# A change to a kernel

A Trainium2 kernel in raw Bass. Each change is traced through the code before it is run; then its result is given, and at the end why.

## The inputs

From the reference program:

~~~python
kernel_name = 'mk_adaln_d1_jaxref_r4_20a058'
_drawn_inputs = setup_inputs
def setup_inputs(seed: int=0):
    np.random.seed(seed)
    _w = jnp.asarray
    def _L0_attn_setup():
        import jax, jax.numpy as jnp
        import numpy as np
        EPS = 1e-06
        key = jax.random.key(seed)
        ks = jax.random.split(key, 8)
        B, S, D = (4, 512, 256)
        sc = 1.0 / np.sqrt(D)
        return {'x_seq': jax.random.normal(ks[0], (B, S, D), jnp.float32), 'Wq': jax.random.normal(ks[1], (D, D), jnp.float32) * sc, 'bq': jax.random.normal(ks[2], (D,), jnp.float32) * 0.01, 'Wk': jax.random.normal(ks[3], (D, D), jnp.float32) * sc, 'bk': jax.random.normal(ks[4], (D,), jnp.float32) * 0.01, 'Wv': jax.random.normal(ks[5], (D, D), jnp.float32) * sc, 'bv': jax.random.normal(ks[6], (D,), jnp.float32) * 0.01, 'gamma': jnp.float32(0.9)}
    _L0_attn_in = _L0_attn_setup()
    def _L0_ffn_setup():
        import jax, jax.numpy as jnp
        import numpy as np
        D_MODEL, D_FF, N_EXP = (256, 1024, 8)
        key = jax.random.key(seed)
        ks = jax.random.split(key, 8)
        s = lambda fan_in: 1.0 / np.sqrt(fan_in)
        x = jax.random.normal(ks[0], (4, 512, D_MODEL), dtype=jnp.float32)
        Wr = jax.random.uniform(ks[1], (N_EXP, D_MODEL), jnp.float32, -s(D_MODEL), s(D_MODEL))
        br = jax.random.uniform(ks[2], (N_EXP,), jnp.float32, -s(D_MODEL), s(D_MODEL))
        W1 = jax.random.uniform(ks[3], (N_EXP, D_FF, D_MODEL), jnp.float32, -s(D_MODEL), s(D_MODEL))
        b1 = jax.random.uniform(ks[4], (N_EXP, D_FF), jnp.float32, -s(D_MODEL), s(D_MODEL))
        W2 = jax.random.uniform(ks[5], (N_EXP, D_MODEL, D_FF), jnp.float32, -s(D_FF), s(D_FF))
        b2 = jax.random.uniform(ks[6], (N_EXP, D_MODEL), jnp.float32, -s(D_FF), s(D_FF))
        return {'x': x, 'Wr': Wr, 'br': br, 'W1': W1, 'b1': b1, 'W2': W2, 'b2': b2}
    _L0_ffn_in = _L0_ffn_setup()
    _L0_c = _w((lambda *s: np.random.randn(*s).astype(np.float32) * 0.05)(2, 256))
    _L0_wmod = _w((lambda *s: np.random.randn(*s).astype(np.float32) * 0.05)(256, 6 * 256) * 256 ** (-0.5))
    _d = {'L0_attn_x_seq': _L0_attn_in['x_seq'], 'L0_attn_Wq': _L0_attn_in['Wq'], 'L0_attn_bq': _L0_attn_in['bq'], 'L0_attn_Wk': _L0_attn_in['Wk'], 'L0_attn_bk': _L0_attn_in['bk'], 'L0_attn_Wv': _L0_attn_in['Wv'], 'L0_attn_bv': _L0_attn_in['bv'], 'L0_attn_gamma': _L0_attn_in['gamma'], 'L0_ffn_Wr': _L0_ffn_in['Wr'], 'L0_ffn_br': _L0_ffn_in['br'], 'L0_ffn_W1': _L0_ffn_in['W1'], 'L0_ffn_b1': _L0_ffn_in['b1'], 'L0_ffn_W2': _L0_ffn_in['W2'], 'L0_ffn_b2': _L0_ffn_in['b2'], 'L0_c': _L0_c, 'L0_wmod': _L0_wmod}
    _x0 = _d['L0_attn_x_seq']
    _d['L0_attn_x_seq'] = jax.random.normal(jax.random.fold_in(jax.random.key(seed), 1), (2, 2048, 256), dtype=_x0.dtype)
    del _x0
    return _d
def setup_inputs(seed=0):
    import zlib
    import numpy as np
    out = dict(_drawn_inputs(seed))
    spreads = {}
    factors = {'L0_attn_Wq': 5.674,
     'L0_attn_bq': 8.0,
     'L0_attn_Wk': 4.985,
     'L0_attn_bk': 8.0,
     'L0_attn_bv': 8.0,
     'L0_ffn_br': 3.467,
     'L0_ffn_b1': 8.0,
     'L0_ffn_b2': 8.0}
    for name, (base, spread) in spreads.items():
        noise = np.random.default_rng([zlib.crc32(name.encode()), seed]).standard_normal(out[name].shape)
        drawn = base * np.exp(spread * noise) if base else spread * noise
        out[name] = jnp.asarray(drawn.astype(out[name].dtype))
    for name, factor in factors.items():
        out[name] = (out[name] * factor).astype(out[name].dtype)
    return out
~~~

## The kernel

This version passes the check below. Parts that the changes do not touch are left out, as marked.

~~~python
from contextlib import ExitStack
import numpy as np
import concourse.bass as bass
from concourse import mybir
F32 = mybir.dt.float32
F16 = mybir.dt.float16
I32 = mybir.dt.int32
ALU = mybir.AluOpType
ACT = mybir.ActivationFunctionType
AX_X, AX_XY = mybir.AxisListType.X, mybir.AxisListType.XY
P = 128
B, S, D = 2, 2048, 256
DK = D // P
NE, F = 8, 1024
FK = F // P
NTOK = B * S
NCH = NTOK // P
NT = NCH + NE - 1
DZ = D + 1
LN_EPS, DEN_EPS = 1e-5, 1e-6
INIT = B * (DK + 1) + 3
LOAD, STATS, NORM, XPOSE, PROJ, SCORE, ATTEND, NORM2, XPOSE2, LOGIT = -6, -3, -2, -1, 0, 1, 2, 3, 4, 5
COLS = {}
# ... lines 24 to 28 left out
NCONST = _at
NM = 2 * NE
MW = DK * F
ACT_CHUNKS = 8
TOP = 14
EXPONENT = 0x7F800000
EXP_ONE = 1 << 23
HID_SCALE = 2.0 ** -23
# ... lines 37 to 39 left out
    def put(name, value):
        a, b = COLS[name]
        c[:, a:b] = value
# ... lines 43 to 52 left out
def need(eng, sem, count):
    if isinstance(count, int) and count <= 0:
        return
    eng.wait_ge(sem, count)
def slots(eng, unroll, first, loop, last, slot):
    for k in range(first, loop[0]):
        for u in range(unroll):
            slot(k, u)
    if loop[1] > loop[0]:
        with eng.Fori(loop[0], loop[1], 1) as k:
            for u in range(unroll):
                slot(k, u)
    for k in range(loop[1], last + 1):
        for u in range(unroll):
            slot(k, u)
def item(k, u, lag, unroll, count):
    q, r = divmod(u - lag, unroll)
    g = k + q
    n = g * unroll + r
    if isinstance(n, int) and not 0 <= n < count:
        return None
    return n, g, r
ATT = (B, -3, (4, 13), 18)
ATT_S = (B, -3, (4, 4), 18)
FFN = (4, -1, (2, 9), 9)
MAX, HI, LO = 0, 1, 2
PIECES, STAGES = 4, 4
def build(nc, x, wqkv, bqk, bvb, gamma, wr, brb, w_raw, b1, b2b, c_t, wmod, consts, out):
    rows = nc.dram_tensor("token_rows", [NTOK, 2 * D], F32, kind="Internal").ap()
    mods = nc.dram_tensor("mod_rows", [1, B * 4 * D], F32, kind="Internal").ap()
    with ExitStack() as ctx:
        def sb(name, shape, dt=F32):
            return ctx.enter_context(nc.sbuf_tensor(name, shape, dt))
        def sem(name):
            return ctx.enter_context(nc.semaphore(name))
        bank = {n: ctx.enter_context(nc.psum_tensor(f"ps_{n}", [P, 512], F32))
                for n in ("o", "kv0", "kv1", "qk", "va", "x", "h", "k")}
        w = sb("w", [P, NM + 1, 2, MW], F16)
        w_scale = sb("w_scale", [P, NM])
        w_unscale = sb("w_unscale", [P, NM])
        w_floor = sb("w_floor", [P, NM])
# ... lines 94 to 99 left out
        b1_sb = sb("b1_sb", [P, NE, FK])
# ... lines 101 to 103 left out
        gate_a, shift_b, scale_b, gate_b = (mod_rows_sb[:, :, i, :] for i in range(4))
# ... lines 105 to 107 left out
        slot_token = sb("slot_token", [P, NT], I32)
        slot_late = sb("slot_late", [P, NT])
        slot_early = sb("slot_early", [P, NT])
        tile_matrix = sb("tile_matrix", [P, NT], I32)
        arena = sb("arena", [P, 9216])
        at = [0]
        def cut(*shape):
            n = int(np.prod(shape))
            v = arena[:, at[0]:at[0] + n]
            at[0] += n
            assert at[0] <= 9216, at
            if len(shape) == 2:
                v = v.rearrange("p (a b) -> p a b", a=shape[0])
            if len(shape) == 3:
                v = v.rearrange("p (a b c) -> p a b c", a=shape[0], b=shape[1])
            return v
# ... lines 124 to 133 left out
        xn2 = cut(B, D)
        h2 = cut(B, D)
        h2_t = cut(B, DK, P)
        state = cut(B, DK, DZ + 1)
        small = sb("small", [P, 64])
        st1, st2 = sb("st1", [P, B, 6]), sb("st2", [P, B, 6])
        mv1, mv2 = sb("mv1", [P, B, 2]), sb("mv2", [P, B, 2])
        rs1, rs2 = sb("rs1", [P, B, 4]), sb("rs2", [P, B, 4])
        den = sb("den", [P, B, 2])
        attended = sb("attended", [P, B, D])
        att_end = at[0]
        at[0] = 0
        tok = cut(4, 2 * D)
        hid = cut(FK, P)
        done_rows = cut(2, D)
        gate_now = cut(4, D)
        gate_part = cut(2, 2, D)
        tok_s = cut(2, DK * P)
        hid_s = cut(2, FK * P)
        b1_now = cut(4, FK)
        assert at[0] <= 9216
        idx_in = sb("idx_in", [P, 4], I32)
        idx_out = sb("idx_out", [P, 2], I32)
        tok_parts = tok_s.bitcast(F16).rearrange("p r (i k t) -> p r i k t", i=2, k=DK)
        hid_parts = hid_s.bitcast(F16).rearrange("p r (i f t) -> p r i f t", i=2, f=FK)
        w1_now = w[:, NM]
        scale_now = sb("scale_now", [P, 4, 2])
        spare = w[:, 10:13].rearrange("p m i c -> p (m i c)").bitcast(F32)
        wmod_sb = spare[:, 0:DK * 6 * D].rearrange("p (k m) -> p k m", k=DK)
        _o = DK * 6 * D
        c_sb = spare[:, _o:_o + 4].rearrange("p (k b) -> p k b", k=DK)
        c_exp = spare[:, _o + 4:_o + 8].rearrange("p (k b) -> p k b", k=DK)
        c_silu = spare[:, _o + 8:_o + 12].rearrange("p (k b) -> p k b", k=DK)
        sign_sb = spare[0:B, _o + 16:_o + 16 + D]
        mag_sb = spare[0:B, _o + 16 + D:_o + 16 + 2 * D]
        raw_sb = spare[0:B, _o + 16 + 2 * D:_o + 16 + 3 * D]
        mod2_sb = spare[0:B, _o + 16 + 3 * D:_o + 16 + 7 * D]
        raw_w = w[:].rearrange("p m i c -> p m (i c)").bitcast(F32)
        gamma_sb, fixed = small[:, 0:1], small[:, 8:11]
# ... lines 173 to 177 left out
        hid_unit, y_unit = small[:, 44:45], small[:, 45:46]
# ... lines 179 to 181 left out
        def con(name):
            a, b = COLS[name]
            return cst[:, a:b]
# ... lines 185 to 195 left out
        (s_wmaxh, s_wboth, s_wmax, s_wbits, s_wscale, s_whi, s_wlo) = map(sem, (
            "w_max_halves", "w_max_lane", "w_max_all", "w_scale_step", "w_scale_ready", "w_hi_ready", "w_lo_ready"))
        s_ready = sem("tile_constants_all_ready")
        s_w1 = sem("w1_half_copied")
        s_gpart, s_gate = sem("gate_part_ready"), sem("gate_ready")
# ... lines 201 to 209 left out
        (s_st1, s_mv1, s_rs1s, s_rs1, s_xn1, s_xt, s_ht) = map(sem, (
            "stats1", "mean_var1", "rstd1_step", "rstd1", "xn1_ready", "x_transposed", "h_t_ready"))
        (s_qkp, s_vp, s_q, s_k, s_qg, s_v) = map(sem, (
            "qk_projected", "v_projected", "q_ready", "k_ready", "qg_ready", "v_ready"))
        (s_kx, s_kg, s_sc, s_att) = map(sem, ("k_transposed", "kg_ready", "scores_done", "att_ready"))
        (s_o, s_kv, s_state, s_den, s_rden, s_atn, s_x1) = map(sem, (
            "attended_done", "kv_done", "state_ready", "den_ready", "rden_ready", "attended_ready", "x1_ready"))
        (s_st2, s_mv2, s_rs2s, s_rs2, s_xn2, s_h2s, s_h2) = map(sem, (
            "stats2", "mean_var2", "rstd2_step", "rstd2", "xn2_ready", "h2_step", "h2_ready"))
        (s_h2x, s_h2t, s_lg, s_lgr) = map(sem, ("h2_transposed", "h2_t_ready", "logits_done", "logits_ready"))
        s_sx = [sem(f"x1_stored_{b}") for b in range(B)]
        s_sh = [sem(f"h2_stored_{b}") for b in range(B)]
        s_route, s_chosen, s_rank, s_bits, s_ids, s_routed = map(sem, (
            "route_step", "chosen_ready", "ranks_done", "slots_hot", "ids_done", "routed"))
        s_in = [sem(f"tokens_gathered_{r}") for r in range(4)]
        s_out = [sem(f"rows_scattered_{r}") for r in range(2)]
        (s_idx, s_prep, s_preps, s_tx, s_tt, s_hp, s_ha, s_hd, s_hx, s_hta, s_htd, s_y, s_ys, s_done) = map(sem, (
            "index_copied", "tile_constants_ready", "tile_constants_step", "tokens_transposed", "tok_t_ready",
            "hidden_done", "hidden_ready_act", "hidden_ready_dve", "hidden_transposed", "hid_t_ready_act",
            "hid_t_ready_dve", "y_done", "y_step", "rows_done"))
        scratch = arena[:, 4 * 2 * D:9216]
        chosen16 = scratch[:, 384:512].bitcast(F16)
        top, best = scratch[:, 0:NCH], scratch[:, 320:320 + NCH]
        hot = scratch[:, 64:64 + NCH * NE].rearrange("p (n e) -> p n e", e=NE)
        chosen_ne = chosen16.rearrange("p (e n) -> p n e", e=NE)
        minus_slot = scratch[:, 3392 + NCH * NT // 2:3392 + NCH * NT // 2 + NCH]
        distance = scratch[:, 6144:7168].rearrange("p (n s) -> p n s", s=P)
        in_tile = scratch[:, 2112:2112 + NCH * NT].bitcast(F16).rearrange("p (n i t) -> p n i t", i=2, t=NT)
        hot_tile = scratch[:, 3392:3392 + NCH * NT // 2].bitcast(F16).rearrange("p (n t) -> p n t", t=NT)
        in_slot = scratch[:, 4096:4096 + NCH * P // 2].bitcast(F16).rearrange("p (n s) -> p n s", s=P)
        block = ctx.enter_context(nc.Block())
        def att_item(k, u, lag):
            return item(k, u, lag, B, NCH)
        def ffn_item(k, u, lag):
            return item(k, u, lag, FFN[0], NT)
        def alone(eng, *waits):
            for w, c in waits:
                need(eng, w, c)
                eng.sem_inc(s_marks, 1)
        def matrix_at(k, lag):
            m = k - lag
            return m if not isinstance(m, int) or 0 <= m < NM else None
        def landing(m):
            return (m + STAGES - 1 - (NM - 1) % STAGES) % STAGES + NM + 1 - STAGES
        def piece(v, i):
            return v[:, i * (MW // PIECES):(i + 1) * (MW // PIECES)]
        def raw_piece(m, i):
            return piece(raw_w[:, bass.ds(landing(m), 1), :].rearrange("p a c -> p (a c)"), i)
        def part_piece(m, part, i):
            return piece(w[:, bass.ds(m, 1), part, :].rearrange("p a c -> p (a c)"), i)
        def load_matrix(eng, m):
            alone(eng, (s_wraw, 16 * m), (s_wlo, m - STAGES + 1))
            eng.dma_start(raw_w[:, bass.ds(landing(m), 1), :].rearrange("p a c -> p (a c)"),
                          w_raw[bass.ds(m, 1)].rearrange("a p c -> p (a c)")).then_inc(s_wraw, 16)
        def token_row(g, r):
            return r * S + g * P
        @block.sync
        def _(sp):
            sp.dma_start(c_sb, c_t).then_inc(s_c, 16)
            def slot(k, u):
                if it := att_item(k, u, LOAD):
                    n, g, r = it
                    alone(sp, (s_x[r], g * 16), (s_x1, n - 7))
                    sp.dma_start(x_sb[:, r, bass.ds(g % 4, 1), :].rearrange("p a d -> p (a d)"),
                                 x[bass.ds(token_row(g, r), P), :]).then_inc(s_x[r], 16)
                    if isinstance(n, int) and n == 0:
                        sp.dma_start(cst[:], consts).then_inc(s_const, 16)
                    if isinstance(n, int) and n == 1:
                        sp.dma_start(wqkv_sb[:], wqkv).then_inc(s_wqkv, 16)
                        sp.dma_start(bqk_sb[:], bqk).then_inc(s_wqkv, 16)
                        sp.dma_start(bv_sb[:], bvb).then_inc(s_misc, 16)
                        sp.dma_start(wr_sb[:], wr).then_inc(s_misc, 16)
                        sp.dma_start(br_sb[:], brb).then_inc(s_misc, 16)
                        sp.dma_start(b1_sb[:], b1).then_inc(s_misc, 16)
                if u == 1 and isinstance(k, int) and -2 <= k < STAGES - 2:
                    load_matrix(sp, k + 2)
                if u == 0 and (not isinstance(k, int) or STAGES - 1 <= k < NM - 1):
                    load_matrix(sp, k + 1)
                if it := att_item(k, u, ATTEND):
                    n, g, r = it
                    alone(sp, (s_sx[r], g * 16), (s_x1, n + 1))
                    sp.dma_start(rows[bass.ds(token_row(g, r), P), 0:D], x1_sb[:, r, :]).then_inc(s_sx[r], 16)
                if isinstance(k, int) and k in (-1, 0) and u == 1:
                    i, (a, b) = k + 2, ((0, D), (D, 4 * D))[k + 1]
                    sp.wait_ge(s_modb_ready, i)
                    if i == 2:
                        sp.wait_ge(s_modl, 16)
                    sp.dma_start(mods.rearrange("a (b m) -> (a b) m", b=B)[:, a:b], mod2_sb[:, a:b]).then_inc(s_modd, 16)
                    sp.wait_ge(s_modd, 16 * i)
                    sp.dma_start(mod_rows_sb[:].rearrange("p b m d -> p b (m d)")[:, :, a:b],
                                 mods.rearrange("a (b m) -> a b m", b=B)[:, :, a:b].to_broadcast([P, B, b - a])
                                 ).then_inc(s_modl, 16)
                if isinstance(k, int) and (k, u) == (1, 0):
                    sp.dma_start(b2_sb[:], b2b).then_inc(s_b2, 16)
                if it := att_item(k, u, NORM2):
                    n, g, r = it
                    alone(sp, (s_sh[r], g * 16), (s_h2, n + 1))
                    sp.dma_start(rows[bass.ds(token_row(g, r), P), D:2 * D], h2[:, r, :]).then_inc(s_sh[r], 16)
            slots(sp, *ATT, slot)
        @block.gpsimd
        def _(pool):
            for b in range(B):
                for k in range(DK):
                    pool.memset(state[:, b, k, :], 0.0).then_inc(s_init, 1)
                pool.memset(v_ext[:, b, D:DZ], 1.0).then_inc(s_init, 1)
            def inverse_deviation(n, r, s_mv, mv, rs, s_step, s_free, s_ready):
                pool.wait_ge(s_mv, n + 1)
                need(pool, s_free, n - 1)
                pool.tensor_tensor(rs[:, r, 0:1], mv[:, r, 1:2], fixed[:, 1:2], ALU.add).then_inc(s_step, 1)
                pool.wait_ge(s_step, 3 * n + 1)
                pool.tensor_tensor(rs[:, r, 1:2], rs[:, r, 0:1], fixed[:, 0:1], ALU.pow).then_inc(s_step, 1)
                pool.wait_ge(s_step, 3 * n + 2)
                pool.tensor_tensor(rs[:, r, 3:4], mv[:, r, 0:1], rs[:, r, 1:2], ALU.mult).then_inc(s_step, 1)
                pool.wait_ge(s_step, 3 * n + 3)
                pool.tensor_tensor(rs[:, r, 2:3], rs[:, r, 3:4], fixed[:, 2:3], ALU.mult).then_inc(s_ready, 1)
            for i, value in enumerate((-0.5, LN_EPS, -1.0)):
                pool.memset(fixed[:, i:i + 1], value).then_inc(s_init, 1)
            pool.wait_ge(s_init, INIT)
            def slot(k, u):
                if it := att_item(k, u, NORM):
                    n, g, r = it
                    inverse_deviation(n, r, s_mv1, mv1, rs1, s_rs1s, s_xn1, s_rs1)
                if it := att_item(k, u, NORM2):
                    n, g, r = it
                    inverse_deviation(n, r, s_mv2, mv2, rs2, s_rs2s, s_xn2, s_rs2)
                    if isinstance(n, int) and n == 0:
                        pool.wait_ge(s_modl, 32)
                    pool.wait_ge(s_xn2, n + 1)
                    need(pool, s_h2x, n - 1)
                    need(pool, s_sh[r], 16 * g)
                    pool.tensor_tensor(xn2[:, r, :], xn2[:, r, :], scale_b[:, r, :], ALU.mult).then_inc(s_h2s, 1)
                    pool.wait_ge(s_h2s, n + 1)
                    pool.tensor_tensor(h2[:, r, :], xn2[:, r, :], shift_b[:, r, :], ALU.add).then_inc(s_h2, 1)
                if isinstance(k, int) and (k, u) == (1, 0):
                    pool.wait_ge(s_bound, 1)
                    pool.partition_all_reduce(b1_all, b1_max, P, bass.bass_isa.ReduceOp.max).then_inc(s_bmax, 1)
                    pool.wait_ge(s_xmost, 1)
                    pool.partition_all_reduce(x_all, x_most[:, 0:2], P, bass.bass_isa.ReduceOp.max).then_inc(s_xall, 1)
                if u == 0 and (m := matrix_at(k, MAX + 1)) is not None:
                    alone(pool, (s_wboth, m + 1))
                    pool.partition_all_reduce(all_max, lane_max, P, bass.bass_isa.ReduceOp.max).then_inc(s_wmax, 1)
                if it := att_item(k, u, PROJ):
                    n, g, r = it
                    if isinstance(n, int) and n == 0:
                        pool.wait_ge(s_decay, 1)
                    pool.wait_ge(s_q, n + 1)
                    need(pool, s_o, n - 1)
                    pool.tensor_tensor(qg_t[:, r], q_t[:, r],
                                       power[:].unsqueeze(1).to_broadcast([P, DK, P]),
                                       ALU.mult).then_inc(s_qg, 1)
            slots(pool, *ATT, slot)
            for b in range(B):
                pool.wait_ge(s_sx[b], 16 * (NCH // B))
                pool.wait_ge(s_sh[b], 16 * (NCH // B))
            pool.wait_ge(s_x1, NCH)
            pool.memset(tok, 0.0).then_inc(s_idx, 1)
            pool.wait_ge(s_hot, 1)
            pool.tensor_tensor(in_tile[:, :, 0, :], hot_tile, con("chunk_less").unsqueeze(2).to_broadcast([P, NCH, NT]),
                               ALU.mult).then_inc(s_numbers, 1)
            pool.wait_ge(s_idx, 1)
            pool.wait_ge(s_tokens, 1)
            def slot(k, u):
                if it := ffn_item(k, u, -1):
                    n, g, r = it
                    pool.wait_ge(s_gpart, n + 1)
                    need(pool, s_done, n - 3)
                    pool.tensor_tensor(gate_now[:, r, :], gate_part[:, r % 2, 0, :], gate_part[:, r % 2, 1, :],
                                       ALU.add).then_inc(s_gate, 1)
                if it := ffn_item(k, u, 1):
                    n, g, r = it
                    landed = 16 * (2 * g + r // 2)
                    need(pool, s_out[r % 2], landed)
                    pool.tensor_copy(idx_out[:, r % 2:r % 2 + 1], slot_token[:, bass.ds(n, 1)]).then_inc(s_preps, 1)
                    pool.wait_ge(s_ys, 2 * n + 2)
                    pool.tensor_tensor(done_rows[:, r % 2, :], done_rows[:, r % 2, :], tok[:, r, 0:D],
                                       ALU.add).then_inc(s_done, 1)
                    alone(pool, (s_preps, n + 1), (s_done, n + 1))
                    pool.indirect_dma_start(out, bass.IndirectOffsetOnAxis(idx_out[:, r % 2:r % 2 + 1], 0),
                                            done_rows[:, r % 2, :], None, bounds_check=NTOK - 1,
                                            oob_is_err=False).then_inc(s_out[r % 2], 16)
                if it := ffn_item(k, u, -3):
                    n, g, r = it
                    need(pool, s_done, n - 3)
                    pool.tensor_copy(idx_in[:, r:r + 1], slot_token[:, bass.ds(n, 1)]).then_inc(s_idx, 1)
                    alone(pool, (s_idx, n + 2), (s_in[r], 16 * g))
                    pool.indirect_dma_start(tok[:, r, :], None, rows,
                                            bass.IndirectOffsetOnAxis(idx_in[:, r:r + 1], 0),
                                            bounds_check=NTOK - 1, oob_is_err=False).then_inc(s_in[r], 16)
                    if isinstance(n, int) and n == 0:
                        pool.wait_ge(s_routed, 1)
                    m = pool.value_load(tile_matrix[0:1, bass.ds(n, 1)], min_val=0, max_val=NM - 2)
                    b1_of = b1_sb[:].rearrange("p e (a f) -> p (e a) f", a=2)[:, bass.ds(m, 2), :]
                    pool.tensor_tensor(b1_now[:, r, :], b1_of.rearrange("p a f -> p (a f)"),
                                       w_scale[:, bass.ds(m, 1)].to_broadcast([P, FK]), ALU.mult).then_inc(s_prep, 1)
                    pool.tensor_tensor(scale_now[:, r, 0:1], w_unscale[:, bass.ds(m, 1)],
                                       w_unscale[:, bass.ds(m + 1, 1)], ALU.mult).then_inc(s_prep, 1)
                    pool.wait_ge(s_prep, 2 * n + 2)
                    pool.tensor_tensor(b1_now[:, r, :], b1_now[:, r, :], hid_unit.to_broadcast([P, FK]), ALU.mult)
                    pool.tensor_tensor(scale_now[:, r, 1:2], scale_now[:, r, 0:1], y_unit,
                                       ALU.mult).then_inc(s_ready, 1)
            slots(pool, *FFN, slot)
            for r in range(2):
                pool.wait_ge(s_out[r], 16 * ((NT + 1 - r) // 2))
        @block.scalar
        def _(act):
            act.dma_start(gamma_sb, gamma).then_inc(s_gamma, 16)
            for i, (a, b) in enumerate(((0, 2 * D), (2 * D, 3 * D), (3 * D, 6 * D))):
                act.dma_start(wmod_sb[:, :, a:b], wmod[:, :, a:b]).then_inc(s_cmod[i], 16)
            act.wait_ge(s_c, 16)
            act.activation(c_exp, c_sb, ACT.Exp, scale=-1.0).then_inc(s_cexp, 1)
            def hi_piece(k, u, j):
                if (m := matrix_at(k, HI + 1 - u)) is not None:
                    i = 2 * (1 - u) + j
                    if i == 0:
                        act.wait_ge(s_wscale, m + 1)
                        if isinstance(m, int) and m > NM - STAGES:
                            act.wait_ge(s_wlo, m)
                    act.activation(part_piece(m, 0, i), raw_piece(m, i), ACT.Copy,
                                   scale=w_scale[:, bass.ds(m, 1)]).then_inc(s_whi, 1)
            def slot(k, u):
                if it := att_item(k, u, SCORE):
                    n, g, r = it
                    act.wait_ge(s_kx, n + 1)
                    need(act, s_kv, n - 1)
                    act.activation(kg[:, r, :], bank["k"][:, 0:D], ACT.Copy,
                                   scale=decay[:, P - 1:P]).then_inc(s_kg, 1)
                if it := att_item(k, u, NORM2):
                    n, g, r = it
                    act.wait_ge(s_rs2, n + 1)
                    need(act, s_h2, n - 1)
                    act.activation(xn2[:, r, :], x1_sb[:, r, :], ACT.Identity, bias=rs2[:, r, 2:3],
                                   scale=rs2[:, r, 1:2]).then_inc(s_xn2, 1)
                if it := att_item(k, u, PROJ):
                    n, g, r = it
                    act.wait_ge(s_qkp, n + 1)
                    need(act, s_sc, n - 1)
                    need(act, s_qg, n - 1)
                    for h in range(DK):
                        last = act.activation(q_t[:, r, h, :], bank["qk"][:, h * P:(h + 1) * P], ACT.Relu,
                                              bias=bqk_sb[:, 0, h:h + 1])
                    last.then_inc(s_q, 1)
                    for h in range(DK):
                        last = act.activation(k_t[:, r, h, :], bank["qk"][:, D + h * P:D + (h + 1) * P], ACT.Relu,
                                              bias=bqk_sb[:, 1, h:h + 1])
                    last.then_inc(s_k, 1)
                if it := att_item(k, u, XPOSE2):
                    n, g, r = it
                    act.wait_ge(s_h2x, n + 1)
                    need(act, s_lg, n - 1)
                    act.activation(h2_t[:, r], bank["h"][:, 0:D].rearrange("p (k t) -> p k t", k=DK),
                                   ACT.Copy).then_inc(s_h2t, 1)
                hi_piece(k, u, 0)
                if it := att_item(k, u, XPOSE):
                    n, g, r = it
                    act.wait_ge(s_xt, n + 1)
                    if isinstance(n, int) and n == 0:
                        act.wait_ge(s_modt_ready, 1)
                    need(act, s_vp, n - 1)
                    for h in range(DK):
                        last = act.activation(h_t[:, r, h, :], bank["x"][:, h * P:(h + 1) * P], ACT.Identity,
                                              bias=mod_t[:, h, r:r + 1], scale=mod_t[:, DK + h, r:r + 1])
                    last.then_inc(s_ht, 1)
                if it := att_item(k, u, NORM):
                    n, g, r = it
                    act.wait_ge(s_rs1, n + 1)
                    need(act, s_xt, n - 1)
                    act.activation(xn1[:, r, :], x_sb[:, r, bass.ds(g % 4, 1), :].rearrange("p a d -> p (a d)"),
                                   ACT.Identity, bias=rs1[:, r, 2:3], scale=rs1[:, r, 1:2]).then_inc(s_xn1, 1)
                hi_piece(k, u, 1)
            slots(act, *ATT, slot)
            act.wait_ge(s_minus, 1)
            for i in range(ACT_CHUNKS):
                n = NCH - ACT_CHUNKS + i
                last = act.activation(distance[:, i, :], con("slot_no"), ACT.Abs, bias=minus_slot[:, n:n + 1])
            last.then_inc(s_distance, 1)
            act.wait_ge(s_distance, 1)
            act.activation(in_slot[:, NCH - ACT_CHUNKS:NCH, :], distance, ACT.Relu, bias=con("ones")[:, 0:1],
                           scale=-1.0).then_inc(s_act_bits, 1)
            act.wait_ge(s_idx, 1)
            def hidden(n, r, h):
                act.wait_ge(s_hp, 2 * n + h + 1)
                act.wait_ge(s_ready, n + 1)
                need(act, s_hlo, 2 * n + h - 1)
                for f in range(4 * h, 4 * h + 4):
                    last = act.activation(hid[:, f, :], bank[("qk", "va")[h]][:, (f % 4) * P:(f % 4 + 1) * P],
                                          ACT.Relu, bias=b1_now[:, r, f:f + 1], scale=HID_SCALE)
                last.then_inc(s_ha, 1)
            def hidden_hi(n, r, h):
                act.wait_ge(s_ha, 2 * n + h + 1)
                need(act, s_y, n - 1)
                act.activation(hid_parts[:, r % 2, 0, 4 * h:4 * h + 4, :], hid[:, 4 * h:4 * h + 4, :],
                               ACT.Copy).then_inc(s_hhi, 1)
            def slot(k, u):
                if it := ffn_item(k, u, -1):
                    n, g, r = it
                    if isinstance(n, int) and n == 0:
                        act.wait_ge(s_routed, 1)
                    need(act, s_gate, n - 1)
                    act.activation(gate_part[:, r % 2, 0, :], gate_b[:, 0, :], ACT.Copy,
                                   scale=slot_early[:, bass.ds(n, 1)])
                    act.activation(gate_part[:, r % 2, 1, :], gate_b[:, 1, :], ACT.Copy,
                                   scale=slot_late[:, bass.ds(n, 1)]).then_inc(s_gpart, 1)
                if it := ffn_item(k, u, 0):
                    hidden(it[0], it[2], 0)
                    hidden_hi(it[0], it[2], 0)
                if it := ffn_item(k, u, -1):
                    n, g, r = it
                    act.wait_ge(s_tx, n + 1)
                    need(act, s_hp, 2 * (n - 1))
                    act.activation(tok_parts[:, r % 2, 0], bank["h"][:, 0:D].rearrange("p (k t) -> p k t", k=DK),
                                   ACT.Copy, scale=x_scale).then_inc(s_thi, 1)
                if it := ffn_item(k, u, 0):
                    hidden(it[0], it[2], 1)
                    hidden_hi(it[0], it[2], 1)
            slots(act, *FFN, slot)
        @block.vector
        def _(dve):
            steps = [0]
            def step(ins):
                steps[0] += 1
                ins.then_inc(s_setup, 1)
                dve.wait_ge(s_setup, steps[0])
# ... lines 532 to 545 left out
            def first_stats(k, u):
                if it := att_item(k, u, STATS):
                    n, g, r = it
                    dve.wait_ge(s_x[r], 16 * (g + 1))
                    dve.bn_stats(st1[:, r, :], x_sb[:, r, g % 4, :]).then_inc(s_st1, 1)
# ... lines 551 to 556 left out
            def mod_widths():
# ... lines 558 to 560 left out
                dve.tensor_scalar(mod_t[:, DK:2 * DK, :], m[:, DK:2 * DK, :], 1.0, None,
                                  ALU.add).then_inc(s_modt_ready, 1)
            def gate(to, src):
                step(dve.tensor_copy(raw_sb, src))
# ... lines 565 to 568 left out
            def first_gate():
                dve.wait_ge(s_modb, 1)
                gate(mod2_sb[:, 0:D], bank["o"][0:B, 0:D]).then_inc(s_modb_ready, 1)
                dve.wait_ge(s_modb_ready, 1)
# ... lines 573 to 582 left out
            def b1_bound():
                dve.wait_ge(s_misc, 64)
                dve.tensor_reduce(b1_max, b1_sb[:], AX_X, ALU.max, apply_absolute_value=True).then_inc(s_bound, 1)
            def scale_of(largest, scale, unscale, s_step, base, s_to):
                dve.tensor_scalar(bits.bitcast(I32), largest.bitcast(I32), EXPONENT, None,
                                  ALU.bitwise_and).then_inc(s_step, 1)
# ... lines 589 to 591 left out
                dve.tensor_scalar(unscale.bitcast(I32), bits.bitcast(I32), float(-TOP * EXP_ONE), None,
                                  ALU.add).then_inc(s_to, 1)
            def token_scale():
                dve.wait_ge(s_xall, 1)
# ... lines 596 to 606 left out
            def consts16():
                dve.tensor_copy(c16[:, 0:P], con("before"))
                dve.tensor_copy(c16[:, P:2 * P], con("ones"))
                step(dve.tensor_copy(c16[:, 2 * P:3 * P + NT], cst[:, COLS["slot_no"][0]:COLS["tile_no"][1]]))
# ... lines 611 to 632 left out
            def hop(ins):
                hops[0] += 1
                ins.then_inc(s_route, 1)
                dve.wait_ge(s_route, hops[0])
            def choose(a, b):
# ... lines 638 to 645 left out
                return dve.tensor_tensor(chosen_ne[:, a:b], hot[:, a:b], best[:, a:b].unsqueeze(2).to_broadcast(shape),
                                         ALU.is_equal)
            def slot(k, u):
                attend, score = att_item(k, u, ATTEND), att_item(k, u, SCORE)
                if attend:
# ... lines 651 to 653 left out
                    dve.wait_ge(s_o, n + 1)
                    dve.tensor_scalar(den[:, r, 0:1], bank["o"][:, D:DZ], DEN_EPS, None, ALU.add).then_inc(s_den, 1)
                first_stats(k, u)
                if attend:
# ... lines 658 to 670 left out
                if attend:
# ... lines 672 to 675 left out
                    dve.tensor_tensor(x1_sb[:, r, :], attended[:, r, :], x_sb[:, r, g % 4, :],
                                      ALU.add).then_inc(s_x1, 1)
                    dve.wait_ge(s_kv, n + 1)
                    for h in range(DK):
# ... lines 680 to 690 left out
                if it := att_item(k, u, LOGIT):
# ... lines 692 to 694 left out
                    dve.wait_ge(s_lg, n + 1)
                    dve.tensor_tensor(logits[:, n, :], bank["h"][:, D:D + NE], br_sb[:], ALU.add).then_inc(s_lgr, 1)
                if it := att_item(k, u, PROJ):
                    n, g, r = it
# ... lines 699 to 701 left out
                    need(dve, s_kv, n - 1)
                    dve.tensor_tensor(v_ext[:, r, 0:D], bank["va"][:, 0:D], bv_sb[:], ALU.add).then_inc(s_v, 1)
                lo_piece(k, u, 1)
                if (k, u) == (1, 0):
# ... lines 706 to 766 left out
            dve.tensor_tensor(hot_tile, pos_tile.unsqueeze(2).to_broadcast([P, NCH, NT]),
                              con("tile_no").unsqueeze(1).to_broadcast([P, NCH, NT]), ALU.is_equal).then_inc(s_hot, 1)
            dve.tensor_scalar(minus_slot, pos_slot_i, -1.0, None, ALU.mult).then_inc(s_minus, 1)
            hop(dve.tensor_copy(pos_slot, pos_slot_i))
# ... lines 771 to 782 left out
            hop(dve.tensor_tensor(token_f, token_f, bank["x"][:, NT:2 * NT], ALU.add))
            dve.tensor_copy(slot_token[:], token_f).then_inc(s_tokens, 1)
            dve.tensor_scalar(slot_late[:], token_f, float(S), None, ALU.is_ge)
            dve.tensor_scalar(slot_early[:], token_f, float(S), None, ALU.is_lt).then_inc(s_routed, 1)
            dve.wait_ge(s_idx, 1)
            dve.wait_ge(s_b2, 16)
            def hidden_lo(n, r, h):
                dve.wait_ge(s_hhi, 2 * n + h + 1)
                dve.tensor_tensor(hid_parts[:, r % 2, 1, 4 * h:4 * h + 4, :], hid[:, 4 * h:4 * h + 4, :],
                                  hid_parts[:, r % 2, 0, 4 * h:4 * h + 4, :], ALU.subtract).then_inc(s_hlo, 1)
            def last_tile(it):
                return isinstance(it[0], int) and it[0] == NT - 1
            def copy_w1(m, n, i):
                if i == 1:
                    need(dve, s_hp, 2 * n)
                of = w[:, bass.ds(m, 1)].rearrange("p a i (h f) -> p (a i h) f", h=DK)
                now = w1_now.rearrange("p i (h f) -> p (i h) f", h=DK)
                dve.tensor_copy(now[:, :, i * F // 2:(i + 1) * F // 2],
                                of[:, :, i * F // 2:(i + 1) * F // 2]).then_inc(s_w1, 1)
            def slot(k, u):
                if it := ffn_item(k, u, -1):
                    alone(dve, (s_hp, 2 * it[0] - 1))
                    m = dve.value_load(tile_matrix[0:1, bass.ds(it[0], 1)], min_val=0, max_val=NM - 2)
                    copy_w1(m, it[0], 0)
                    if cur := ffn_item(k, u, 0):
                        hidden_lo(cur[0], cur[2], 0)
                    copy_w1(m, it[0], 1)
                    n, g, r = it
                    dve.wait_ge(s_thi, n + 1)
                    dve.scalar_tensor_tensor(tok_parts[:, r % 2, 1],
                                             bank["h"][:, 0:D].rearrange("p (k t) -> p k t", k=DK), x_scale,
                                             tok_parts[:, r % 2, 0], ALU.mult, ALU.subtract).then_inc(s_tlo, 1)
                if it := ffn_item(k, u, 0):
                    if last_tile(it):
                        hidden_lo(it[0], it[2], 0)
                    hidden_lo(it[0], it[2], 1)
                if it := ffn_item(k, u, 1):
                    n, g, r = it
                    alone(dve, (s_out[r % 2], 16 * (2 * g + r // 2)), (s_y, n + 1))
                    m = dve.value_load(tile_matrix[0:1, bass.ds(n, 1)], min_val=0, max_val=NM - 2)
                    b2_of = b2_sb[:].rearrange("p e (a d) -> p (e a) d", a=2)[:, bass.ds(m, 2), :]
                    dve.scalar_tensor_tensor(done_rows[:, r % 2, :], bank["o"][:, 0:D], scale_now[:, r, 1:2],
                                             b2_of.rearrange("p a d -> p (a d)"), ALU.mult, ALU.add).then_inc(s_ys, 1)
                    dve.wait_ge(s_gate, n + 1)
                    dve.wait_ge(s_ys, 2 * n + 1)
                    dve.tensor_tensor(done_rows[:, r % 2, :], done_rows[:, r % 2, :], gate_now[:, r, :],
                                      ALU.mult).then_inc(s_ys, 1)
            slots(dve, *FFN, slot)
        @block.tensor
        def _(pe):
            pe.wait_ge(s_csilu, 1)
            pe.wait_ge(s_cmod[0], 16)
            for m in range(2 * DK):
                for k in range(DK):
                    last = pe.matmul(bank["k"][:, m * B:(m + 1) * B], wmod_sb[:, k, m * P:(m + 1) * P],
                                     c_silu[:, k, :], start=(k == 0), stop=(k == DK - 1))
            last.then_inc(s_modt, 1)
            def mod_rows(name, a, b):
# ... lines 841 to 843 left out
                return last
            def slot(k, u):
                if it := att_item(k, u, ATTEND):
                    n, g, r = it
# ... lines 848 to 942 left out
            last.then_inc(s_ids, 1)
            pe.wait_ge(s_routed, 1)
            pe.wait_ge(s_wlo, NM)
            parts = ((0, 0), (0, 1), (1, 0))
            def slot(k, u):
                if it := ffn_item(k, u, 0):
                    n, g, r = it
                    pe.wait_ge(s_tlo, n + 1)
                    for i, name in enumerate(("qk", "va")):
                        pe.wait_ge(s_w1, 2 * n + i + 1)
                        need(pe, s_ha, 2 * n + i - 1)
                        for f in range(4 * i, 4 * i + 4):
                            for q, (a, b) in enumerate(parts):
                                for h in range(DK):
                                    at_w = h * F + f * P
                                    last = pe.matmul(bank[name][:, (f % 4) * P:(f % 4 + 1) * P],
                                                     w1_now[:, a, at_w:at_w + P], tok_parts[:, r % 2, b, h, :],
                                                     start=(q == 0 and h == 0), stop=(q == 2 and h == DK - 1))
                        last.then_inc(s_hp, 1)
                if it := ffn_item(k, u, -1):
                    n, g, r = it
                    pe.wait_ge(s_in[r], 16 * (g + 1))
                    need(pe, s_tlo, n)
                    for h in range(DK):
                        last = pe.transpose(bank["h"][:, h * P:(h + 1) * P],
                                            tok[:, r, D + h * P:D + (h + 1) * P], ident)
                    last.then_inc(s_tx, 1)
                if it := ffn_item(k, u, 1):
                    n, g, r = it
                    m = pe.value_load(tile_matrix[0:1, bass.ds(n, 1)], min_val=0, max_val=NM - 2)
                    pe.wait_ge(s_hlo, 2 * n + 2)
                    need(pe, s_ys, 2 * n - 1)
                    for f in range(FK):
                        for q, (a, b) in enumerate(parts):
                            last = pe.matmul(bank["o"][:, 0:D], hid_parts[:, r % 2, b, f, :],
                                             w[:, bass.ds(m + 1, 1), a, f * D:(f + 1) * D].rearrange("p a d -> p (a d)"),
                                             start=(f == 0 and q == 0), stop=(f == FK - 1 and q == 2))
                    last.then_inc(s_y, 1)
            slots(pe, *FFN, slot)
def kernel(L0_attn_x_seq, L0_attn_Wq, L0_attn_bq, L0_attn_Wk, L0_attn_bk, L0_attn_Wv, L0_attn_bv, L0_attn_gamma,
# ... lines 983 to 985 left out
    def by_width(a):
        a = np.asarray(a)
        return np.moveaxis(a.reshape(*a.shape[:-1], -1, P), -1, 0)
    def rows_of(a, shape):
        return np.broadcast_to(np.asarray(a).reshape(1, -1), (P, int(np.prod(shape)))).reshape(P, *shape)
# ... lines 991 to 1012 left out
    for name, a in laid.items():
        a = np.ascontiguousarray(a)
        arrays[f"in_{name}"] = a
        args.append(nc.dram_tensor(f"in_{name}", a.shape, mybir.dt.from_np(a.dtype), kind="ExternalInput").ap())
    args.append(nc.dram_tensor("out_rows", (NTOK, D), F32, kind="ExternalOutput").ap())
# ... lines 1018 to 1021 left out
~~~

## The check

Each version is built for the chip and then run in the instruction-level simulator with its race detector on. The run must end, and the outputs must be finite and agree with the reference within bounds. A version can fail by a data race, a semaphore race, a deadlock, NaN or inf, wrong values, a read of memory that it has not written, or a refusal by the build. The simulator fills memory that was never written with NaN and refuses most reads of bytes that still belong to an earlier tile. The race detector takes semaphore waits and drains, with what follows from them, as order. Queue order serves between TensorE's matmuls and transposes, except in the row-tile case below; on another engine it does not order a compute instruction's write after an earlier compute instruction's read, whatever the distance. It also counts as data races, when nothing orders them, two engines on one PSUM bank and 32-partition quadrant, reads included; two matmuls from different row tiles of one tiling mode into one bank and quadrant; and two Pool instructions in which different Q7 cores both read or both write the same 16 partitions, the cores being counted from each operand's start partition. A wait on an engine's compute instruction covers its earlier compute instructions. Most reads of SBUF or PSUM bytes last written under another tensor's name are refused, padding included.

## Change 1, to the kernel above

~~~diff
--- before.py
+++ after.py
@@ -75,6 +75,7 @@
 ATT = (B, -3, (4, 13), 18)
 ATT_S = (B, -3, (4, 4), 18)
 FFN = (4, -1, (2, 9), 9)
+FFN_S = (4, -1, (2, 2), 9)
 MAX, HI, LO = 0, 1, 2
 PIECES, STAGES = 4, 4
 def build(nc, x, wqkv, bqk, bvb, gamma, wr, brb, w_raw, b1, b2b, c_t, wmod, consts, out):
@@ -145,19 +146,17 @@
         at[0] = 0
         tok = cut(4, 2 * D)
         hid = cut(FK, P)
-        done_rows = cut(2, D)
+        done_rows = cut(4, D)
         gate_now = cut(4, D)
-        gate_part = cut(2, 2, D)
+        gate_part = cut(2, D)
         tok_s = cut(2, DK * P)
         hid_s = cut(2, FK * P)
-        b1_now = cut(4, FK)
+        consts_now = cut(4, FK + 2)
         assert at[0] <= 9216
-        idx_in = sb("idx_in", [P, 4], I32)
-        idx_out = sb("idx_out", [P, 2], I32)
+        tile_consts = sb("tile_consts", [P, NE, FK + 2])
         tok_parts = tok_s.bitcast(F16).rearrange("p r (i k t) -> p r i k t", i=2, k=DK)
         hid_parts = hid_s.bitcast(F16).rearrange("p r (i f t) -> p r i f t", i=2, f=FK)
         w1_now = w[:, NM]
-        scale_now = sb("scale_now", [P, 4, 2])
         spare = w[:, 10:13].rearrange("p m i c -> p (m i c)").bitcast(F32)
         wmod_sb = spare[:, 0:DK * 6 * D].rearrange("p (k m) -> p k m", k=DK)
         _o = DK * 6 * D
@@ -222,9 +221,9 @@
         s_route, s_chosen, s_rank, s_bits, s_ids, s_routed = map(sem, (
             "route_step", "chosen_ready", "ranks_done", "slots_hot", "ids_done", "routed"))
         s_in = [sem(f"tokens_gathered_{r}") for r in range(4)]
-        s_out = [sem(f"rows_scattered_{r}") for r in range(2)]
-        (s_idx, s_prep, s_preps, s_tx, s_tt, s_hp, s_ha, s_hd, s_hx, s_hta, s_htd, s_y, s_ys, s_done) = map(sem, (
-            "index_copied", "tile_constants_ready", "tile_constants_step", "tokens_transposed", "tok_t_ready",
+        s_out = [sem(f"rows_scattered_{r}") for r in range(4)]
+        (s_idx, s_prep, s_tx, s_tt, s_hp, s_ha, s_hd, s_hx, s_hta, s_htd, s_y, s_ys, s_done) = map(sem, (
+            "tokens_cleared", "tile_constants_step", "tokens_transposed", "tok_t_ready",
             "hidden_done", "hidden_ready_act", "hidden_ready_dve", "hidden_transposed", "hid_t_ready_act",
             "hid_t_ready_dve", "y_done", "y_step", "rows_done"))
         scratch = arena[:, 4 * 2 * D:9216]
@@ -367,49 +366,49 @@
             pool.tensor_tensor(in_tile[:, :, 0, :], hot_tile, con("chunk_less").unsqueeze(2).to_broadcast([P, NCH, NT]),
                                ALU.mult).then_inc(s_numbers, 1)
             pool.wait_ge(s_idx, 1)
+            pool.wait_ge(s_wscale, NM)
+            of_scale = w_scale[:].rearrange("p (e a) -> p e a", a=2)
+            of_unscale = w_unscale[:].rearrange("p (e a) -> p e a", a=2)
+            pool.tensor_tensor(tile_consts[:, :, 0:FK], b1_sb[:], of_scale[:, :, 0:1].to_broadcast([P, NE, FK]),
+                               ALU.mult).then_inc(s_prep, 1)
+            pool.tensor_tensor(tile_consts[:, :, FK:FK + 1], of_unscale[:, :, 0:1], of_unscale[:, :, 1:2],
+                               ALU.mult).then_inc(s_prep, 1)
+            pool.wait_ge(s_prep, 2)
+            pool.tensor_tensor(tile_consts[:, :, 0:FK], tile_consts[:, :, 0:FK],
+                               hid_unit.unsqueeze(2).to_broadcast([P, NE, FK]), ALU.mult).then_inc(s_prep, 1)
+            pool.tensor_tensor(tile_consts[:, :, FK:FK + 1], tile_consts[:, :, FK:FK + 1],
+                               y_unit.unsqueeze(2).to_broadcast([P, NE, 1]), ALU.mult).then_inc(s_prep, 1)
+            pool.wait_ge(s_prep, 4)
             pool.wait_ge(s_tokens, 1)
             def slot(k, u):
-                if it := ffn_item(k, u, -1):
-                    n, g, r = it
-                    pool.wait_ge(s_gpart, n + 1)
+                done, ahead = ffn_item(k, u, 1), ffn_item(k, u, -3)
+                if done:
+                    n, g, r = done
+                    pool.wait_ge(s_ys, 2 * n + 2)
+                    pool.tensor_tensor(done_rows[:, r, :], done_rows[:, r, :], tok[:, r, 0:D],
+                                       ALU.add).then_inc(s_done, 1)
+                if ahead:
+                    n, g, r = ahead
+                    if n == 0:
+                        pool.wait_ge(s_routed, 1)
+                    m = pool.value_load(tile_matrix[0:1, n:n + 1], min_val=0, max_val=NM - 2)
+                    consts_of = tile_consts[:].rearrange("p e (a f) -> p (e a) f", a=2)[:, bass.ds(m, 2), :]
                     need(pool, s_done, n - 3)
-                    pool.tensor_tensor(gate_now[:, r, :], gate_part[:, r % 2, 0, :], gate_part[:, r % 2, 1, :],
-                                       ALU.add).then_inc(s_gate, 1)
-                if it := ffn_item(k, u, 1):
-                    n, g, r = it
-                    landed = 16 * (2 * g + r // 2)
-                    need(pool, s_out[r % 2], landed)
-                    pool.tensor_copy(idx_out[:, r % 2:r % 2 + 1], slot_token[:, bass.ds(n, 1)]).then_inc(s_preps, 1)
-                    pool.wait_ge(s_ys, 2 * n + 2)
-                    pool.tensor_tensor(done_rows[:, r % 2, :], done_rows[:, r % 2, :], tok[:, r, 0:D],
-                                       ALU.add).then_inc(s_done, 1)
-                    alone(pool, (s_preps, n + 1), (s_done, n + 1))
-                    pool.indirect_dma_start(out, bass.IndirectOffsetOnAxis(idx_out[:, r % 2:r % 2 + 1], 0),
-                                            done_rows[:, r % 2, :], None, bounds_check=NTOK - 1,
-                                            oob_is_err=False).then_inc(s_out[r % 2], 16)
-                if it := ffn_item(k, u, -3):
-                    n, g, r = it
-                    need(pool, s_done, n - 3)
-                    pool.tensor_copy(idx_in[:, r:r + 1], slot_token[:, bass.ds(n, 1)]).then_inc(s_idx, 1)
-                    alone(pool, (s_idx, n + 2), (s_in[r], 16 * g))
+                    pool.tensor_copy(consts_now[:, r, :], consts_of.rearrange("p a f -> p (a f)")).then_inc(s_ready, 1)
+                    need(pool, s_in[r], 16 * g)
                     pool.indirect_dma_start(tok[:, r, :], None, rows,
-                                            bass.IndirectOffsetOnAxis(idx_in[:, r:r + 1], 0),
+                                            bass.IndirectOffsetOnAxis(slot_token[:, n:n + 1], 0),
                                             bounds_check=NTOK - 1, oob_is_err=False).then_inc(s_in[r], 16)
-                    if isinstance(n, int) and n == 0:
-                        pool.wait_ge(s_routed, 1)
-                    m = pool.value_load(tile_matrix[0:1, bass.ds(n, 1)], min_val=0, max_val=NM - 2)
-                    b1_of = b1_sb[:].rearrange("p e (a f) -> p (e a) f", a=2)[:, bass.ds(m, 2), :]
-                    pool.tensor_tensor(b1_now[:, r, :], b1_of.rearrange("p a f -> p (a f)"),
-                                       w_scale[:, bass.ds(m, 1)].to_broadcast([P, FK]), ALU.mult).then_inc(s_prep, 1)
-                    pool.tensor_tensor(scale_now[:, r, 0:1], w_unscale[:, bass.ds(m, 1)],
-                                       w_unscale[:, bass.ds(m + 1, 1)], ALU.mult).then_inc(s_prep, 1)
-                    pool.wait_ge(s_prep, 2 * n + 2)
-                    pool.tensor_tensor(b1_now[:, r, :], b1_now[:, r, :], hid_unit.to_broadcast([P, FK]), ALU.mult)
-                    pool.tensor_tensor(scale_now[:, r, 1:2], scale_now[:, r, 0:1], y_unit,
-                                       ALU.mult).then_inc(s_ready, 1)
-            slots(pool, *FFN, slot)
-            for r in range(2):
-                pool.wait_ge(s_out[r], 16 * ((NT + 1 - r) // 2))
+                if done:
+                    n, g, r = done
+                    pool.wait_ge(s_done, n + 1)
+                    need(pool, s_out[r], 16 * g)
+                    pool.indirect_dma_start(out, bass.IndirectOffsetOnAxis(slot_token[:, n:n + 1], 0),
+                                            done_rows[:, r, :], None, bounds_check=NTOK - 1,
+                                            oob_is_err=False).then_inc(s_out[r], 16)
+            slots(pool, *FFN_S, slot)
+            for r in range(4):
+                pool.wait_ge(s_out[r], 16 * ((NT + 3 - r) // 4))
         @block.scalar
         def _(act):
             act.dma_start(gamma_sb, gamma).then_inc(s_gamma, 16)
@@ -492,7 +491,7 @@
                 need(act, s_hlo, 2 * n + h - 1)
                 for f in range(4 * h, 4 * h + 4):
                     last = act.activation(hid[:, f, :], bank[("qk", "va")[h]][:, (f % 4) * P:(f % 4 + 1) * P],
-                                          ACT.Relu, bias=b1_now[:, r, f:f + 1], scale=HID_SCALE)
+                                          ACT.Relu, bias=consts_now[:, r, f:f + 1], scale=HID_SCALE)
                 last.then_inc(s_ha, 1)
             def hidden_hi(n, r, h):
                 act.wait_ge(s_ha, 2 * n + h + 1)
@@ -505,10 +504,8 @@
                     if isinstance(n, int) and n == 0:
                         act.wait_ge(s_routed, 1)
                     need(act, s_gate, n - 1)
-                    act.activation(gate_part[:, r % 2, 0, :], gate_b[:, 0, :], ACT.Copy,
-                                   scale=slot_early[:, bass.ds(n, 1)])
-                    act.activation(gate_part[:, r % 2, 1, :], gate_b[:, 1, :], ACT.Copy,
-                                   scale=slot_late[:, bass.ds(n, 1)]).then_inc(s_gpart, 1)
+                    act.activation(gate_part[:, r % 2, :], gate_b[:, 0, :], ACT.Copy,
+                                   scale=slot_early[:, bass.ds(n, 1)]).then_inc(s_gpart, 1)
                 if it := ffn_item(k, u, 0):
                     hidden(it[0], it[2], 0)
                     hidden_hi(it[0], it[2], 0)
@@ -804,6 +801,9 @@
                     alone(dve, (s_hp, 2 * it[0] - 1))
                     m = dve.value_load(tile_matrix[0:1, bass.ds(it[0], 1)], min_val=0, max_val=NM - 2)
                     copy_w1(m, it[0], 0)
+                    dve.wait_ge(s_gpart, it[0] + 1)
+                    dve.scalar_tensor_tensor(gate_now[:, it[2], :], gate_b[:, 1, :], slot_late[:, bass.ds(it[0], 1)],
+                                             gate_part[:, it[2] % 2, :], ALU.mult, ALU.add).then_inc(s_gate, 1)
                     if cur := ffn_item(k, u, 0):
                         hidden_lo(cur[0], cur[2], 0)
                     copy_w1(m, it[0], 1)
@@ -818,14 +818,14 @@
                     hidden_lo(it[0], it[2], 1)
                 if it := ffn_item(k, u, 1):
                     n, g, r = it
-                    alone(dve, (s_out[r % 2], 16 * (2 * g + r // 2)), (s_y, n + 1))
+                    alone(dve, (s_out[r], 16 * g), (s_y, n + 1))
                     m = dve.value_load(tile_matrix[0:1, bass.ds(n, 1)], min_val=0, max_val=NM - 2)
                     b2_of = b2_sb[:].rearrange("p e (a d) -> p (e a) d", a=2)[:, bass.ds(m, 2), :]
-                    dve.scalar_tensor_tensor(done_rows[:, r % 2, :], bank["o"][:, 0:D], scale_now[:, r, 1:2],
+                    dve.scalar_tensor_tensor(done_rows[:, r, :], bank["o"][:, 0:D], consts_now[:, r, FK:FK + 1],
                                              b2_of.rearrange("p a d -> p (a d)"), ALU.mult, ALU.add).then_inc(s_ys, 1)
                     dve.wait_ge(s_gate, n + 1)
                     dve.wait_ge(s_ys, 2 * n + 1)
-                    dve.tensor_tensor(done_rows[:, r % 2, :], done_rows[:, r % 2, :], gate_now[:, r, :],
+                    dve.tensor_tensor(done_rows[:, r, :], done_rows[:, r, :], gate_now[:, r, :],
                                       ALU.mult).then_inc(s_ys, 1)
             slots(dve, *FFN, slot)
         @block.tensor
~~~

### Trace

1. The diff, hunk by hunk.
   - `FFN_S = (4, -1, (2, 2), 9)` is a new schedule tuple for Pool.
   - `done_rows` goes from two slots to four, and `gate_part` shrinks to `[2, D]`. `b1_now` becomes `consts_now = cut(4, FK + 2)`. `idx_in`, `idx_out` and `scale_now` go, and `tile_consts` `[P, NE, FK + 2]` arrives.
   - `s_out` has four semaphores, and `s_preps` is gone.
   - Pool forms `tile_consts` once, then copies one expert's record per tile. Its indirect DMAs take offsets straight from `slot_token`.
   - ACT uses `consts_now` as bias and writes only the early gate part.
   - DVE makes `gate_now`, waits on `s_out[r]`, and reads its scale at `consts_now[:, r, FK:FK + 1]`.

2. Schedule. With loop `(2, 2)`, `slots` runs `range(-1, 2)`, no `Fori`, then `range(2, 10)`. That gives t = -4 to 39, all Python integers. Lag -3 gives n = t + 3: n = 0 at k = -1, u = 1, and n = 38 at t = 35. Lag 1 gives n = t - 1, with n = 38 at t = 39. The plain slices `n:n+1` therefore have integer bounds. All 39 tiles are gathered and scattered.

3. Final waits. `16 * ((NT + 3 - r) // 4)` with NT = 39 gives 10, 10, 10, 9 scatters. Tiles 3, 7, ..., 35 are nine, so r = 3 matches. The new name list has 13 targets and 13 strings. `s_idx` now counts only the memset, and each printed wait on it is for 1.

4. Arena, in fp32 columns: `tok` 0–2048, `hid` –3072, `done_rows` –4096, `gate_now` –5120, `gate_part` –5632, `tok_s` –6144, `hid_s` –8192, `consts_now` –8232. That is below 9216. Could `consts_now` overwrite live scratch? `scratch` begins at 2048, so 8192 is the start of `distance`. Pool first copies there after `pool.wait_ge(s_routed, 1)` at n = 0. `s_routed` follows the DVE code that consumes the PE results, so the routing work is past. `gate_now` covers part of `in_tile`. DVE's first write there follows `s_gpart`, which ACT gives only after waiting for `s_routed`. That orders the write.

5. Is `gate_now[:, r]` overwritten early now that DVE is its writer? At slot t DVE writes n = t + 1, whose previous reader is the multiply of tile t - 3. At slot t - 1 DVE waited for `s_ys` at 2(t - 2) + 1 = 2t - 3. The multiply of tile t - 3 brings `s_ys` to 2t - 4. For t = 10 these are 17 and 16, so the reader has finished. The later read of `gate_now` waits for `s_gate` at n + 1. `gate_part` n is written after `s_gate` reaches n - 1, which means tile n - 2 in that slot has been read.

6. `done_rows` at n = 9: r = 1, g = 2. DVE waits for `s_out[1]` at 32, which is the scatters of tiles 1 and 5. Pool adds after `s_ys` 20, then waits for `s_done` 10 before its scatter. The Trainium skill says the full increment of 16 means that a DMA's data has landed, and each slot has its own semaphore, so no partial count of another transfer is accepted.

7. Could the new order deadlock? At slot t Pool first waits for `s_ys` 2t, from DVE at slot t. DVE needs `s_y` t from PE at slot t. Before that PE needs the gather of tile t + 1, which Pool issued at slot t - 2. ACT at slot t needs `s_ready` t + 1, issued by Pool at slot t - 3. DVE at slot t waits for `s_gpart` t + 2. ACT issues that first in its slot, after `s_gate` reaches t, and DVE gave that in slot t - 1. No cycle is found.

8. Reuse of `tok[:, r]` and `consts_now[:, r]`. For n = t + 3 the previous tile is t - 1. `need(pool, s_done, n - 3)` waits for count t, so tile t - 1 is added. Its add follows `s_ys`, hence DVE's scale read, `s_y`, ACT's bias reads and PE's transposes. Both buffers are free.

9. Sources of the precomputed table. Pool waits for `s_wscale` at NM. `b1_sb` was loaded before DVE's `dve.wait_ge(s_misc, 64)`, and Pool has waited for `s_hot`, a late DVE increment. `hid_unit` and `y_unit` come from `token_scale`, left out. Its exact place is not visible, although a call during attention would be covered by `s_hot`. The in-place multiplies follow `s_prep` 2, and the per-tile copies follow `s_prep` 4. This supplies the wait that the Trainium skill's GPSIMD page asks for between dependent Pool instructions. All operands are SBUF and start at partition 0.

10. Who writes every byte of `tile_consts` before the copy? Each expert record has FK + 2 = 10 words, columns 0 to 9.
    - `tile_consts[:, :, 0:FK]` is written twice: columns 0 to 7.
    - `tile_consts[:, :, FK:FK + 1]` is written twice: column 8.
    - Column 9 has no writer. `tile_consts` is a name new in this diff, so no left-out line can write it, and the `sb` tensors are all held open together.

11. Does a copy reach column 9? `rearrange("p e (a f) -> p (e a) f", a=2)` makes rows of five words. `bass.ds(m, 2)` takes two rows. For tile 0 with m = 2e, that is words 10e to 10e + 9: the bias words, the scale and column 9. `pool.tensor_copy(consts_now[:, r, :], ...)` reads all ten words on all 128 partitions. The first copy happens at k = -1, u = 1, for any legal even m.

12. Does the value matter later? ACT reads columns 0 to 7 of `consts_now` and DVE reads column 8. The stray word never enters the arithmetic, so the final rows would be right. The check, however, counts a read of unwritten memory as a failure in itself, and the word is NaN in the simulator.

13. Remaining places. The new DVE `scalar_tensor_tensor` has SBUF operands from partition 0 and a `[P, 1]` scalar. `slot_late` was written before `s_routed`, which reaches DVE again through `s_gpart`. The unrolled Pool code makes 39 value loads. The SBUF total cannot be formed from the printed lines, and the growth is small.

14. Weighing. The ordering of gates, rows, gathers and constants closes. The unwritten tenth word is read on every schedule at the first tile's constant copy. The likely report is a read of never-written memory, with NaN met on the way as the nearest alternative label. A pass would require the simulator to let a NaN word be copied silently.

Verdict before the run: it reads memory that it has not written, or goes out of bounds (chance of passing: 12 in 100).

### Result

The version read memory that it had not written, or went out of bounds.

~~~text
RuntimeError: Attempt to read data for sbuf tensor tile_consts (id: 37) accessed memory that's partially uninitialized
~~~

## Trying a fix

Step 10 found this fault: the message names `tile_consts`, partially uninitialized, and column 9 (`FK + 1`) of each of the eight records has no writer before the ten-word copy of step 11. The repair writes that padding word and keeps the two-row record lookup.

~~~diff
--- before.py
+++ after.py
@@ -368,4 +368,5 @@
             pool.wait_ge(s_idx, 1)
             pool.wait_ge(s_wscale, NM)
+            pool.memset(tile_consts[:, :, FK + 1:FK + 2], 0.0)
             of_scale = w_scale[:].rearrange("p (e a) -> p e a", a=2)
             of_unscale = w_unscale[:].rearrange("p (e a) -> p e a", a=2)
~~~

The memset fills column 9 of all eight records, so every word of the copy has a writer. It precedes the four Pool instructions that raise `s_prep`, and the wait for 4 covers earlier Pool instructions, so no count changes. It starts at partition 0 like its neighbours and touches bytes that they do not write. The remaining risk is a second fault in the reordered tile loop or its left-out surroundings, which the first copy's failure would have hidden. Chance of passing: 84 in 100.

The patched version passed the check.

The pass confirms that word 9 was the only unwritten part of `tile_consts` that the check refused, and the simulator found no second fault (the patched version was not run on a chip). The patch gives the word a writer, but no arithmetic uses the word. By the code, the computed rows are therefore the same with or without the memset, and the patch only quiets the check. It adds no wait. Copying only `FK + 1` words would be another place to mend, untested.

## Why change 1 failed

The rule that decides the case, that a read of unwritten memory fails, comes from the check: a copy must find every word it reads written, used later or not. Before the change, `b1_now` and `scale_now` were separate tiles without padding, and every word of theirs that was read had been written.

By the code, only the checker objects: ACT reads words 0 to 7 of `consts_now`, DVE word 8, and the stray word reaches no arithmetic (chip not run).

The trace in hindsight. Steps 10 and 11 decided it, and they hold. Step 12 rightly found the value unused.

Step 7 has a false slot. `need(act, s_gate, n - 1)` with n = t + 1 asks for count t, which DVE gives with the gate of tile t - 1. DVE makes that gate in slot t - 2, not t - 1. The wait is met even earlier, so the finding of no cycle stands. Step 9 overstates the GPSIMD page, which asks for a wait where one Q7 core reads partitions that a different core wrote. Here all operands start at partition 0, so each core reads its own.

Step 9 rested on the left-out place where `token_scale` is called, and step 4 on left-out routing lines. The patched version's pass settles, for the simulator, the open doubts about ordering, deadlock, space and the final waits, since the patch leaves those parts unchanged.

To carry over. When a change packs constants into a padded record and copies the whole record, list the written columns against the record's width, and check that each padding word the copy reads has a writer before it.
